# A change to a kernel

A Trainium2 kernel in Tile for eight cores. Each change is traced through the code before it is run; then its result is given, and at the end why.

## The inputs

From the reference program:

~~~python
kernel_name = 'mk_xattn_seq_d1_seqx_r4_c0a098'
~~~

The reference program's inputs, by name, type and shape, before any split over the cores:

~~~text
x: bfloat16 [2, 1024, 256]
ctx_768: bfloat16 [2, 154, 192]
L0_xattn_ln1_g: bfloat16 [256]
L0_xattn_ln1_b: bfloat16 [256]
L0_xattn_ln2_g: bfloat16 [256]
L0_xattn_ln2_b: bfloat16 [256]
L0_xattn_ln3_g: bfloat16 [256]
L0_xattn_ln3_b: bfloat16 [256]
L0_xattn_sa_wq: bfloat16 [256, 1024]
L0_xattn_sa_wk: bfloat16 [256, 1024]
L0_xattn_sa_wv: bfloat16 [256, 1024]
L0_xattn_sa_wo: bfloat16 [1024, 256]
L0_xattn_sa_bo: bfloat16 [256]
L0_xattn_ca_wq: bfloat16 [256, 1024]
L0_xattn_ca_wk: bfloat16 [192, 1024]
L0_xattn_ca_wv: bfloat16 [192, 1024]
L0_xattn_ca_wo: bfloat16 [1024, 256]
L0_xattn_ca_bo: bfloat16 [256]
L0_xattn_ff_w1: bfloat16 [256, 2048]
L0_xattn_ff_b1: bfloat16 [2048]
L0_xattn_ff_w2: bfloat16 [1024, 256]
L0_xattn_ff_b2: bfloat16 [256]
~~~

## The kernel

This version passes the check below.

~~~python
import contextlib
import functools
import concourse.bass as bass
from concourse import masks, mybir
from concourse.kernels.custom_comms.operand import DstId, remote_transfer
from concourse.libnrt import (
    TRN2_NUM_CORES_PER_NODE,
    PhysicalAddress,
    get_dma_mask_from_physical,
    logical_to_physical_core_id,
)
BF = mybir.dt.bfloat16
F32 = mybir.dt.float32
ACT = mybir.ActivationFunctionType
ALU = mybir.AluOpType
NODE = TRN2_NUM_CORES_PER_NODE
CHIP = [list(range(8))]
EPS = 1e-5
NH = 16
VW = 65
KW = 512
CW = KW + 2 * 4 * VW
def input_shard_spec():
    return {
        "x": ("core_a", ("core_b", "hbm"), None),
        "ctx_768": ("core_a", None, None),
    }
@functools.cache
def phys_table(node):
    return tuple(logical_to_physical_core_id(lg, node, trn_type="TRN2") for lg in range(NODE))
@functools.cache
def routes(node, lg, targets):
    ps = phys_table(node)
    per = min(16, min(bin(get_dma_mask_from_physical(ps[lg], ps[t])).count("1") for t in targets)) // len(targets)
    taken, out = 0, []
    for t in targets:
        free = get_dma_mask_from_physical(ps[lg], ps[t]) & ~taken
        mine = [e for e in range(16) if free >> e & 1][:per]
        assert len(mine) == per
        m = sum(1 << e for e in mine)
        taken |= m
        out.append((t, m))
    return tuple(out)
def arms_n():
    return NODE if phys_table(0) == phys_table(1) else 4 * NODE
def send_to(node, lg, targets, sem, src, dst_of):
    ps = phys_table(node)
    res = []
    for t, m in routes(node, lg, targets):
        pa = PhysicalAddress.from_phys(ps[t])
        res.append(
            remote_transfer(
                dst_ids=[DstId(rid=pa.rid, pnc=pa.pnc)],
                dma_engine_mask=m,
                remote_sem=sem,
                src=src,
                dst=dst_of(t),
            )
        )
    return res
def kernel(tc, ins, outs):
    nc = tc.nc
    I = {k.replace("L0_xattn_", ""): v for k, v in ins.items()}
    out = outs[0]
    SYNC = mybir.DependencyInfo(mybir.DependencyClass.Sync, mybir.DependencyReason.DATA)
    ENG = mybir.EngineType
    with (
        tc.sbuf_pool(name="const", bufs=1) as cp,
        tc.sbuf_pool(name="work", bufs=3) as wp,
        tc.psum_pool(name="psc", bufs=2) as pss,
        tc.psum_pool(name="psa", bufs=2) as psa,
        tc.psum_pool(name="psm", bufs=2) as psm,
        contextlib.ExitStack() as stack,
    ):
        x_sb = cp.tile([128, 2, 256], BF, name="x_sb")
        nc.sync.dma_start(out=x_sb[:], in_=I["x"].rearrange("o (t p) d -> p (o t) d", p=128))
        vec1 = cp.tile([4, 128], BF, name="vec1")
        for i, n in enumerate(("ln1_g", "ln1_b")):
            nc.scalar.dma_start(out=vec1[2 * i : 2 * i + 2, :], in_=I[n].rearrange("(a b) -> a b", b=128))
        wqkv = cp.tile([128, 3, 2, 1024], BF, name="wqkv")
        WQ = ("sa_wk", "sa_wq", "sa_wv")
        for lo, hi in ((0, 256), (256, 1024)):
            for j, n in enumerate(WQ):
                nc.sync.dma_start(out=wqkv[:, j, :, lo:hi], in_=I[n].rearrange("(k p) n -> p k n", p=128)[:, :, lo:hi])
        ctx_sb = cp.tile([77, 2, 192], BF, name="ctx_sb")
        cwk = cp.tile([96, 2, 1024], BF, name="cwk")
        cwv = cp.tile([96, 2, 1024], BF, name="cwv")
        vec2 = cp.tile([24, 128], BF, name="vec2")
        bo = cp.tile([128, 3, 256], BF, name="bo")
        wo = cp.tile([128, 8, 256], BF, name="wo")
        cwq = cp.tile([128, 2, 1024], BF, name="cwq")
        cwo = cp.tile([128, 8, 256], BF, name="cwo")
        w1 = cp.tile([128, 2, 2048], BF, name="w1")
        w2 = cp.tile([128, 8, 256], BF, name="w2")
        def late_loads(after):
            dmas = [
                (ctx_sb[:], I["ctx_768"].rearrange("o (t p) d -> p (o t) d", p=77)),
                (cwk[:], I["ca_wk"].rearrange("(k p) n -> p k n", p=96)),
                (cwv[:], I["ca_wv"].rearrange("(k p) n -> p k n", p=96)),
            ]
            for i, n in enumerate(("ln2_g", "ln2_b", "ln3_g", "ln3_b")):
                dmas.append((vec2[2 * i : 2 * i + 2, :], I[n].rearrange("(a b) -> a b", b=128)))
            dmas.append((vec2[8:24, :], I["ff_b1"].rearrange("(a b) -> a b", b=128)))
            for j, n in enumerate(("sa_bo", "ca_bo", "ff_b2")):
                dmas.append((bo[:, j], I[n][:].unsqueeze(0).to_broadcast([128, 256])))
            dmas += [
                (wo[:], I["sa_wo"].rearrange("(k p) n -> p k n", p=128)),
                (cwq[:], I["ca_wq"].rearrange("(k p) n -> p k n", p=128)),
                (cwo[:], I["ca_wo"].rearrange("(k p) n -> p k n", p=128)),
                (w1[:], I["ff_w1"].rearrange("(k p) n -> p k n", p=128)),
                (w2[:], I["ff_w2"].rearrange("(k p) n -> p k n", p=128)),
            ]
            for o, i in dmas:
                d = nc.sync.dma_start(out=o, in_=i)
                tc.add_manual_dep(d.ins, after.ins.name, SYNC, reason="after the exchange starts")
        warm = cp.tile([128, 512], BF, name="warm")
        nc.vector.memset(warm[:], 0.0)
        ident = cp.tile([128, 128], BF, name="ident")
        masks.make_identity(nc, ident[:])
        neghalf = cp.tile([128, 1], F32, name="neghalf")
        nc.gpsimd.memset(neghalf[:], -0.5)
        nc.scalar.preload_act_table(ACT.Exp)
        def ps1(shape, dt=F32):
            return psm.tile(shape, dt, tag="m", name="m")
        def pacc():
            return psa.tile([128, 512], F32, tag="acc", name="acc")
        def psc():
            return pss.tile([128, 2, 512], F32, tag="sc", name="sc")
        vec1T = cp.tile([128, 4], F32, name="vec1T")
        vec2T = cp.tile([128, 24], F32, name="vec2T")
        def ln_stats(src, name):
            st = wp.tile([128, 6], F32, tag="st", name="st")
            nc.vector.bn_stats(out=st[:], in_=src)
            mv = wp.tile([128, 2], F32, tag="mv", name="mv")
            nc.vector.bn_aggr(out=mv[:], in_=st[:])
            ve = wp.tile([128, 1], F32, tag="ve", name="ve")
            nc.vector.tensor_scalar(out=ve[:], in0=mv[:, 1:2], scalar1=EPS, scalar2=None, op0=ALU.add)
            rs = wp.tile([128, 1], F32, tag="rs", name="rs")
            nc.gpsimd.tensor_tensor(out=rs[:], in0=ve[:], in1=neghalf[:], op=ALU.pow)
            xh = wp.tile([128, 256], BF, tag="xh", name="xh")
            nc.vector.tensor_scalar(
                out=xh[:], in0=src, scalar1=mv[:, 0:1], scalar2=rs[:], op0=ALU.subtract, op1=ALU.mult
            )
            return xh
        def ln_T(xh, g, b, hT, col, act=False):
            tp = ps1([128, 2, 128], BF)
            for k in range(2):
                nc.tensor.transpose(tp[:, k], xh[:, k * 128 : k * 128 + 128], ident[:])
            for k in range(2):
                o = hT[:, k, col : col + 128]
                if act:
                    nc.scalar.activation(out=o, in_=tp[:, k], func=ACT.Identity, scale=g[:, k : k + 1], bias=b[:, k : k + 1])
                else:
                    nc.vector.tensor_scalar(out=o, in0=tp[:, k], scalar1=g[:, k : k + 1], scalar2=b[:, k : k + 1],
                                            op0=ALU.mult, op1=ALU.add)
        qT = [cp.tile([128, 2, 256], BF, name=f"qT{c}") for c in range(4)]
        kv = [cp.tile([128, CW], BF, name=f"kv{c}") for c in range(4)]
        kvr = [cp.tile([128, 3, CW], BF, name=f"kvr{c}") for c in range(4)]
        gath = [cp.tile([128, 7, 256], BF, name=f"gath{t}") for t in range(2)]
        hT = cp.tile([128, 2, 256], BF, name="hT")
        def kv_views(ap):
            kt = ap[:, 0:KW].rearrange("p (r n) -> p r n", r=2)
            va = ap[:, KW:CW].rearrange("p (t h e) -> p t h e", t=2, h=4)
            return kt, va
        for c in range(4):
            nc.gpsimd.memset(kv_views(kv[c])[1][:, :, :, 64:65], 1.0)
        v2 = cp.tile([77, 2, NH, VW], BF, name="v2")
        nc.gpsimd.memset(v2[:, :, :, 64:65], 1.0)
        def proj_k(c, j=0, dst=None, eng=None):
            kp = ps1([128, 2, 256]) if j == 0 else pacc()[:].rearrange("p (r n) -> p r n", r=2)
            for r in range(2):
                for k in range(2):
                    lo = c * 256 + r * 128
                    nc.tensor.matmul(kp[:, r], lhsT=wqkv[:, j, k, lo : lo + 128], rhs=hT[:, k],
                                     start=(k == 0), stop=(k == 1))
            if j == 0:
                nc.vector.tensor_copy(out=kv_views(kv[c])[0], in_=kp[:])
            elif c == 0:
                nc.scalar.copy(out=qT[c][:], in_=kp[:])
            else:
                nc.vector.tensor_copy(out=qT[c][:], in_=kp[:])
        def proj_v(c):
            va = kv_views(kv[c])[1]
            vp = ps1([128, 2, 256])
            for t in range(2):
                for k in range(2):
                    nc.tensor.matmul(vp[:, t], lhsT=hT[:, k, t * 128 : t * 128 + 128],
                                     rhs=wqkv[:, 2, k, c * 256 : c * 256 + 256], start=(k == 0), stop=(k == 1))
            src = vp[:].rearrange("p t (h e) -> p t h e", h=4)
            if c == 0:
                return nc.vector.tensor_copy(out=va[:, :, :, 0:64], in_=src)
            return nc.scalar.copy(out=va[:, :, :, 0:64], in_=src)
        ctxT = cp.tile([96, 2, 154], BF, name="ctxT")
        k2T = cp.tile([128, 8, 154], BF, name="k2T")
        def f_vec2():
            vps = ps1([128, 24], BF)
            nc.tensor.transpose(vps[:], vec2[:], ident[0:24, 0:24])
            nc.vector.tensor_copy(out=vec2T[:], in_=vps[:])
        def f_ctxT():
            cps = ps1([96, 2, 2, 78], BF)
            for k in range(2):
                for t in range(2):
                    nc.tensor.transpose(cps[:, k, t, 0:77], ctx_sb[:, t, k * 96 : k * 96 + 96], ident[0:77, 0:77])
            nc.vector.tensor_copy(out=ctxT[:].rearrange("p k (t n) -> p k t n", t=2), in_=cps[:, :, :, 0:77])
        def f_k2(j0, n):
            kp = ps1([128, 3, 154])
            for j in range(n):
                for k in range(2):
                    nc.tensor.matmul(kp[:, j], lhsT=cwk[:, k, (j0 + j) * 128 : (j0 + j) * 128 + 128],
                                     rhs=ctxT[:, k], start=(k == 0), stop=(k == 1))
            nc.vector.tensor_copy(out=k2T[:, j0 : j0 + n], in_=kp[:, 0:n])
        def f_v2(t, h):
            vp = ps1([77, 512])
            for k in range(2):
                nc.tensor.matmul(vp[:], lhsT=ctxT[:, k, t * 77 : t * 77 + 77], rhs=cwv[:, k, h * 512 : h * 512 + 512],
                                 start=(k == 0), stop=(k == 1))
            nc.vector.tensor_copy(out=v2[:, t, h * 8 : h * 8 + 8, 0:64],
                                  in_=vp[:].rearrange("p (h e) -> p h e", e=64))
        class Chunk:
            def __init__(self, qsel, ksel, vsel, part, oT, c):
                self.q, self.k, self.v, self.part, self.oT, self.c = qsel, ksel, vsel, part, oT, c
                self.acc = None
                self.pts = {}
            def qk(self, u, items):
                n = len(items)
                part = self.part
                sc = psc()
                for s, (r, kt) in enumerate(items):
                    for hh in range(2):
                        lo = hh * 64
                        nc.tensor.matmul(sc[0:part, hh, s * 128 : s * 128 + 128],
                                         lhsT=self.k(r, kt)[lo : lo + 64], rhs=self.q(r)[lo : lo + 64],
                                         start=True, stop=True)
                pt = wp.tile([128, 2, 512], BF, tag="pt", name="pt", bufs=12)
                nc.scalar.activation(out=pt[0:part], in_=sc[0:part], func=ACT.Exp, scale=0.125)
                self.pts[u] = (pt, items)
            def pv(self, u, last=False):
                first = self.acc is None
                if first:
                    self.acc = pacc()
                pt, items = self.pts.pop(u)
                for s, (r, kt) in enumerate(items):
                    for hh in range(2):
                        idx = r * 2 + hh
                        nc.tensor.matmul(self.acc[:, idx * VW : idx * VW + VW],
                                         lhsT=pt[0 : self.part, hh, s * 128 : s * 128 + 128], rhs=self.v(r, kt, hh),
                                         start=first, stop=last and s >= len(items) - 2, skip_group_check=True)
                        first = False
            def norm(self):
                a = self.acc[:, 0 : 4 * VW].rearrange("p (h e) -> p h e", e=VW)
                rr = wp.tile([128, 4], F32, tag="r", name="r")
                nc.vector.reciprocal(out=rr[:], in_=a[:, :, 64])
                self.o = wp.tile([128, 256], BF, tag="o", name="o")
                nc.vector.tensor_tensor(
                    out=self.o[:].rearrange("p (h e) -> p h e", e=64), in0=a[:, :, 0:64],
                    in1=rr[:].unsqueeze(2).to_broadcast([128, 4, 64]), op=ALU.mult,
                )
            def trans(self):
                tp = ps1([128, 2, 128], BF)
                for j in range(2):
                    nc.tensor.transpose(tp[:, j], self.o[:, j * 128 : j * 128 + 128], ident[:])
                nc.vector.tensor_copy(out=self.oT[:, 2 * self.c : 2 * self.c + 2], in_=tp[:])
        def self_chunk(t, c, oT):
            def src(kt):
                return kv_views(kv[c][:] if kt < 2 else kvr[c][:, kt // 2 - 1])
            return Chunk(
                lambda r: qT[c][:, r, t * 128 : t * 128 + 128],
                lambda r, kt: src(kt)[0][:, r, (kt % 2) * 128 : (kt % 2) * 128 + 128],
                lambda r, kt, hh: src(kt)[1][:, kt % 2, r * 2 + hh],
                128, oT, c,
            )
        def cross_chunk(c, q2T, oT):
            return Chunk(
                lambda r: q2T[:, 2 * c + r],
                lambda r, kt: k2T[:, 2 * c + r, kt * 77 : kt * 77 + 77],
                lambda r, kt, hh: v2[:, kt, 4 * c + 2 * r + hh],
                77, oT, c,
            )
        def out_proj(oT, w, res, dst):
            ps = ps1([128, 256])
            for j in range(8):
                nc.tensor.matmul(ps[:], lhsT=oT[:, j], rhs=w[:, j], start=(j == 0), stop=(j == 7))
            nc.vector.tensor_tensor(out=dst, in0=ps[:], in1=res, op=ALU.add)
        def T(shape, dt, name):
            return [cp.tile(shape, dt, name=f"{name}{t}") for t in range(2)]
        xb, x1, x1b, x2, x2b = (T([128, 256], F32, n) for n in ("xb", "x1", "x1b", "x2", "x2b"))
        oT, oT2, q2T, fT = (T([128, 8, 128], BF, n) for n in ("oT", "oT2", "q2T", "fT"))
        h2T, h3T = (T([128, 2, 128], BF, n) for n in ("h2T", "h3T"))
        y = T([128, 256], BF, "y")
        ge = [cp.tile([128, 8, 128], F32, name=f"ge{t}") for t in range(2)]
        def p_out1(t):
            nc.gpsimd.tensor_tensor(out=xb[t][:], in0=x_sb[:, t], in1=bo[:, 0], op=ALU.add)
            out_proj(oT[t], wo, xb[t][:], x1[t][:])
        xh2, xh3 = {}, {}
        def p_ln2a(t):
            xh2[t] = ln_stats(x1[t][:], "2")
            nc.gpsimd.tensor_tensor(out=x1b[t][:], in0=x1[t][:], in1=bo[:, 1], op=ALU.add)
        def p_ln2b(t):
            ln_T(xh2[t], vec2T[:, 0:2], vec2T[:, 2:4], h2T[t], 0)
        def p_q2(t, g):
            qp = ps1([128, 4, 128])
            for j in range(4):
                for k in range(2):
                    nc.tensor.matmul(qp[:, j], lhsT=cwq[:, k, (4 * g + j) * 128 : (4 * g + j) * 128 + 128],
                                     rhs=h2T[t][:, k], start=(k == 0), stop=(k == 1))
            nc.vector.tensor_copy(out=q2T[t][:, 4 * g : 4 * g + 4], in_=qp[:])
        def p_out2(t):
            out_proj(oT2[t], cwo, x1b[t][:], x2[t][:])
        def p_ln3a(t):
            xh3[t] = ln_stats(x2[t][:], "3")
            nc.gpsimd.tensor_tensor(out=x2b[t][:], in0=x2[t][:], in1=bo[:, 2], op=ALU.add)
        def p_ln3b(t):
            ln_T(xh3[t], vec2T[:, 4:6], vec2T[:, 6:8], h3T[t], 0)
        fps = {}
        def p_ff1(t, g):
            ps = psc()
            for half, off in ((0, 1024), (1, 0)):
                for j in range(4):
                    m = off + (4 * g + j) * 128
                    for k in range(2):
                        nc.tensor.matmul(ps[:, half, j * 128 : j * 128 + 128], lhsT=w1[:, k, m : m + 128],
                                         rhs=h3T[t][:, k], start=(k == 0), stop=(k == 1))
            fps[t, g] = ps
        def p_gelu(t, g):
            ps = fps[t, g]
            for j in range(4):
                m = 4 * g + j
                nc.scalar.activation(out=ge[t][:, m], in_=ps[:, 0, j * 128 : j * 128 + 128], func=ACT.Gelu,
                                     bias=vec2T[:, 16 + m : 17 + m])
                nc.vector.scalar_tensor_tensor(out=fT[t][:, m], in0=ps[:, 1, j * 128 : j * 128 + 128],
                                               scalar=vec2T[:, 8 + m : 9 + m], in1=ge[t][:, m],
                                               op0=ALU.add, op1=ALU.mult)
        def p_ff2(t):
            ps = ps1([128, 256])
            for m in range(8):
                nc.tensor.matmul(ps[:], lhsT=fT[t][:, m], rhs=w2[:, m], start=(m == 0), stop=(m == 7))
            nc.vector.tensor_tensor(out=y[t][:], in0=ps[:], in1=x2b[t][:], op=ALU.add)
        LOC = [(r, kt) for kt in range(2) for r in range(2)]
        REM = [[(r, kt) for kt in (2 * i, 2 * i + 1) for r in range(2)] for i in (1, 2, 3)]
        S = {(t, c): self_chunk(t, c, oT[t]) for t in range(2) for c in range(4)}
        X = {(t, c): cross_chunk(c, q2T[t], oT2[t]) for t in range(2) for c in range(4)}
        for t in range(2):
            nc.gpsimd.memset(gath[t][:], 0.0)
        cc = stack.enter_context(
            tc.collective(replica_groups=CHIP, shared_outs=[k[:] for k in kvr + gath], sems=6)
        )
        order = tc.manual_schedule(engines={ENG.PE, ENG.Activation})
        with order:
            wps = psc()
            for i in range(9):
                nc.tensor.matmul(wps[:, 0], lhsT=warm[:, 0:128], rhs=warm[:], start=True, stop=True)
            vps = ps1([128, 4], BF)
            nc.tensor.transpose(vps[:], vec1[:], ident[0:4, 0:4])
            nc.vector.tensor_copy(out=vec1T[:], in_=vps[:])
            xh = [ln_stats(x_sb[:, t], "1") for t in range(2)]
            ln_T(xh[0], vec1T[:, 0:2], vec1T[:, 2:4], hT, 0)
            ln_T(xh[1], vec1T[:, 0:2], vec1T[:, 2:4], hT, 128, act=True)
            gate = None
            pend = []
            for c in range(4):
                for part in range(3):
                    if part == 0:
                        proj_k(c)
                    elif part == 1:
                        proj_k(c, 1)
                    else:
                        g = proj_v(c)
                        if c == 2:
                            gate = g
                        pend += [(0, c), (1, c)]
                    if part != 1 and (c or part == 2) and part != 2 and pend:
                        k = pend.pop(0)
                        S[k].qk(0, LOC)
                    elif part == 2 and c and pend:
                        k = pend.pop(0)
                        S[k].qk(0, LOC)
            for k in pend:
                S[k].qk(0, LOC)
        late_loads(gate)
        for arm in tc.SwitchCoreId([ENG.Pool], n=arms_n()):
            lg, node = arm.logical, arm.node_id_4 & 1
            base = lg - lg % 4
            targets = tuple(base + (lg + d) % 4 for d in (1, 2, 3))
            for c in range(4):
                cc.remote_dma_fused(
                    send_to(node, lg, targets, cc.sems[c].sem, kv[c][:], lambda t: kvr[c][:, (lg - t - 1) % 4])
                )
        for c in range(4):
            cc.wait_inc(cc.sems[c], 15, acquire=[kvr[c][:]])
        fill0 = [f_ctxT, f_vec2] + [lambda j=j, n=n: f_k2(j, n) for j, n in ((0, 3), (3, 3), (6, 2))]
        fill0 += [lambda t=t, h=h: f_v2(t, h) for t in range(2) for h in range(2)]
        fill1 = [lambda: p_out1(0), lambda: p_ln2a(0), None, None, lambda: p_ln2b(0), lambda: p_q2(0, 0), lambda: p_q2(0, 1)]
        fills = {(0, 1, 1): fill0, (1, 1, 1): fill1}
        with tc.manual_schedule(engines={ENG.PE, ENG.Activation}):
            units = [(t, c, u) for t in range(2) for c in range(4) for u in (1, 2, 3)]
            queue = []
            trans = []
            def finish_unit(i):
                t, c, u = units[i]
                ch = S[t, c]
                if u == 1:
                    ch.pv(0)
                ch.pv(u, last=(u == 3))
                if u == 3:
                    ch.norm()
                    trans.append((i + 1, ch))
                while trans and trans[0][0] <= i:
                    trans.pop(0)[1].trans()
            for i, (t, c, u) in enumerate(units):
                S[t, c].qk(u, REM[u - 1])
                queue += fills.pop((t, c, u), [])
                if i >= 2:
                    finish_unit(i - 2)
                if queue:
                    f = queue.pop(0)
                    if f:
                        f()
            for f in queue:
                if f:
                    f()
            X[0, 0].qk(0, LOC)
            finish_unit(len(units) - 2)
            X[0, 1].qk(0, LOC)
            finish_unit(len(units) - 1)
            def cross_done(t, c):
                X[t, c].pv(0, last=True)
                X[t, c].norm()
            cross_done(0, 0)
            X[0, 2].qk(0, LOC)
            for _, ch in trans:
                ch.trans()
            p_out1(1)
            p_ln2a(1)
            cross_done(0, 1)
            X[0, 3].qk(0, LOC)
            X[0, 0].trans()
            cross_done(0, 2)
            X[0, 1].trans()
            cross_done(0, 3)
            X[0, 2].trans()
            p_ln2b(1)
            p_q2(1, 0)
            p_q2(1, 1)
            X[0, 3].trans()
            X[1, 0].qk(0, LOC)
            X[1, 1].qk(0, LOC)
            p_out2(0)
            p_ln3a(0)
            cross_done(1, 0)
            X[1, 2].qk(0, LOC)
            cross_done(1, 1)
            X[1, 3].qk(0, LOC)
            X[1, 0].trans()
            p_ln3b(0)
            cross_done(1, 2)
            X[1, 1].trans()
            cross_done(1, 3)
            p_ff1(0, 0)
            p_gelu(0, 0)
            X[1, 2].trans()
            p_ff1(0, 1)
            p_gelu(0, 1)
            X[1, 3].trans()
            p_out2(1)
            p_ln3a(1)
            p_ff2(0)
            p_ln3b(1)
            for g in range(2):
                p_ff1(1, g)
                p_gelu(1, g)
            p_ff2(1)
        def gather(t):
            for arm in tc.SwitchCoreId([ENG.Pool], n=arms_n()):
                lg, node = arm.logical, arm.node_id_4 & 1
                r, root = lg % 8, lg - lg % 8
                if r:
                    for tt in t:
                        cc.remote_dma_fused(
                            send_to(node, lg, (root,), cc.sems[4 + tt].sem, y[tt][:], lambda _: gath[tt][:, r - 1])
                        )
                else:
                    cc.wait_entry_barrier(synchronizes=[gath[tt][:] for tt in t])
                    for tt in t:
                        cc.wait_inc(cc.sems[4 + tt], 3 * 16 + 4 * 8, acquire=[gath[tt][:]])
            for tt in t:
                o = out.rearrange("b (c t p) d -> t p (b c) d", t=2, p=128)[tt]
                nc.sync.dma_start(out=o[:, 0], in_=y[tt][:])
                nc.sync.dma_start(out=o[:, 1:8], in_=gath[tt][:])
        gather((0, 1))
~~~

## The check

Each version is built for the chip and then run in the instruction-level simulator with its race detector on. The run must end, and the outputs must be finite and agree with the reference within bounds. A version can fail by a data race, a semaphore race, a deadlock, NaN or inf, wrong values, a read of memory that it has not written, or a refusal by the build. The simulator fills memory that was never written with NaN and refuses most reads of bytes that still belong to an earlier tile. Tile gives a tile its slot at its first write; tiles of one tag take their slots in the order in which the code first writes them, while other ready work may be reordered; a deadlock over slots is found when the kernel is built.

## Change 1, to the kernel above

~~~diff
--- before.py
+++ after.py
@@ -344,6 +344,7 @@
         cc = stack.enter_context(
             tc.collective(replica_groups=CHIP, shared_outs=[k[:] for k in kvr + gath], sems=6)
         )
+        CH = [(0, 0), (1, 0), (0, 1), (0, 2), (1, 1), (0, 3), (1, 2), (1, 3)]
         order = tc.manual_schedule(engines={ENG.PE, ENG.Activation})
         with order:
             wps = psc()
@@ -365,7 +366,7 @@
                         proj_k(c, 1)
                     else:
                         g = proj_v(c)
-                        if c == 2:
+                        if c == 3:
                             gate = g
                         pend += [(0, c), (1, c)]
                     if part != 1 and (c or part == 2) and part != 2 and pend:
@@ -376,6 +377,8 @@
                         S[k].qk(0, LOC)
             for k in pend:
                 S[k].qk(0, LOC)
+            S[CH[0]].pv(0)
+            S[CH[1]].pv(0)
         late_loads(gate)
         for arm in tc.SwitchCoreId([ENG.Pool], n=arms_n()):
             lg, node = arm.logical, arm.node_id_4 & 1
@@ -390,25 +393,25 @@
         fill0 = [f_ctxT, f_vec2] + [lambda j=j, n=n: f_k2(j, n) for j, n in ((0, 3), (3, 3), (6, 2))]
         fill0 += [lambda t=t, h=h: f_v2(t, h) for t in range(2) for h in range(2)]
         fill1 = [lambda: p_out1(0), lambda: p_ln2a(0), None, None, lambda: p_ln2b(0), lambda: p_q2(0, 0), lambda: p_q2(0, 1)]
-        fills = {(0, 1, 1): fill0, (1, 1, 1): fill1}
+        fills = {(1, 1): fill0, (6, 2): fill1}
         with tc.manual_schedule(engines={ENG.PE, ENG.Activation}):
-            units = [(t, c, u) for t in range(2) for c in range(4) for u in (1, 2, 3)]
+            units = [(i, u) for i in range(8) for u in (1, 2, 3)]
             queue = []
             trans = []
             def finish_unit(i):
-                t, c, u = units[i]
-                ch = S[t, c]
-                if u == 1:
-                    ch.pv(0)
+                n, u = units[i]
+                ch = S[CH[n]]
+                if u == 2 and 0 < n < 7:
+                    S[CH[n + 1]].pv(0)
                 ch.pv(u, last=(u == 3))
                 if u == 3:
                     ch.norm()
                     trans.append((i + 1, ch))
                 while trans and trans[0][0] <= i:
                     trans.pop(0)[1].trans()
-            for i, (t, c, u) in enumerate(units):
-                S[t, c].qk(u, REM[u - 1])
-                queue += fills.pop((t, c, u), [])
+            for i, (n, u) in enumerate(units):
+                S[CH[n]].qk(u, REM[u - 1])
+                queue += fills.pop((n, u), [])
                 if i >= 2:
                     finish_unit(i - 2)
                 if queue:
~~~

### Trace

1. Hunks in diff order.
 - A new list `CH` fixes the chunk order over `S`: indices 0 to 7 are (0,0), (1,0), (0,1), (0,2), (1,1), (0,3), (1,2), (1,3).
 - `gate` becomes `proj_v(3)`'s copy instead of `proj_v(2)`'s; it orders the late loads on the sync queue.
 - `S[CH[0]].pv(0)` and `S[CH[1]].pv(0)` are added at the end of the first schedule block (tag `acc` in `psa`, tag `pt`).
 - The `fills` keys become (1,1) and (6,2). They touch `ctxT`, `k2T`, `v2`, and for `fill1` `oT[0]`, `x1[0]`, `h2T[0]`, `q2T[0]`.
 - `units` becomes (chunk number, u), and `pv(0)` of chunk n+1 moves to the finish of chunk n at u=2. `oT` is written in a new order.

2. Is each name in `CH` a real chunk, each once? `S` holds t in 0..1 and c in 0..3. The eight entries cover t=0 with c=0,1,2,3 at indices 0, 2, 3, 5 and t=1 with c=0,1,2,3 at indices 1, 4, 6, 7. None is doubled or missing.

3. The gate. `late_loads(gate)` makes each sync DMA depend on `after.ins`. For c=3 `proj_v` returns `nc.scalar.copy(...)`, the same kind of object as for c=2. Could that copy wait on a late load? It needs `vp`, hence `hT` and `wqkv`, both loaded earlier. The added `pv(0)` calls read only `pt`, `kv[0]` and no late tile. No cycle arises from this hunk.

4. Prelude `pv(0)`. The first reader of `kv[0]`'s V part is now in the first block. `proj_v(0)` copies columns 0:64 of each head, and `memset(kv_views(kv[c])[1][:, :, :, 64:65], 1.0)` writes the ones column; both come earlier in the code. The `pt` tiles of (0,0) and (1,0) were written by their `qk(0, LOC)`, since the loop pops both at c=1, before the new lines. All bytes read there have a writer.

5. Are two `acc` slots enough? The first block's four `proj_k(c, 1)` tiles are released by the `qT` copies. Then CH0 and CH1 take both slots.
 - Finish of unit (0,2): `0 < n` is false, so no new tile.
 - Finish of (0,3): `norm` reads CH0's accumulator, and its slot can be freed.
 - Finish of (1,2): `S[CH[2]].pv(0)` takes that slot while CH1 is live, giving two.
 - Finish of (1,3): CH1 normed. Finish of (2,2): CH3 opens. The middle trips repeat this.
 - Finish of (6,2): CH7 opens after CH5's norm. At n=7 nothing opens.
 
 The cross chunks' `pv` calls begin after CH7's norm. No slot cycle on `acc`.

6. Accumulation flags. `first` is true only where `self.acc is None`, so each chunk's `pv(0)` issues one `start=True` matmul in its own bank. The Trainium skill's PSUM page says that such a matmul clears the bits of its whole bank on the quadrants written, so the other three column groups overwrite on first touch and later units add. The two open chunks hold separate banks, because each `pacc` tile is a full 2 KiB bank. `pv(0)` precedes `pv(1)` for every chunk: chunk n+1's comes at (n,2) for n=1..6, and CH0's and CH1's in the prelude.

7. Tag `pt`, 12 slots. After the first block 8 LOC tiles were written and 2 consumed, leaving 6. Units 0, 1 and 2 raise this to 9 before `finish_unit(0)` frees one; each later trip adds one and frees at least one. The peak of 9 is below 12.

8. `fill0` timing. (1,1) is unit 3, and the old key (0,1,1) was also unit 3. The nine entries pop on trips 3 to 11. So the queue is empty from trip 12.

9. `fill1` timing. Key (6,2) is unit 6*3+1 = 19. Its first entry is `p_out1(0)`, which runs `out_proj(oT[0], wo, ...)`: `lhsT=oT[:, j]` for j=0..7. Are all of `oT[0]`'s eight columns written by then? The writers are the `trans` calls of t=0 chunks: `out=self.oT[:, 2 * self.c : 2 * self.c + 2]`. The last is (0,3) at index 5, columns 6:8.
 - Chunk 5's units are 15, 16, 17. `finish_unit(17)` runs on trip 19, calls `norm`, and does `trans.append((18, ch))`.
 - In the same call `while trans and trans[0][0] <= i` tests 18 <= 17, which is false. No transpose.
 - Still on trip 19, `if queue: f = queue.pop(0)` pops `p_out1(0)`, because step 8 left the queue empty and `queue += fills.pop(...)` came just before.
 - Trip 20 runs `finish_unit(18)`: 18 <= 18, and only now is `ch.trans()` for (0,3) called.

10. Does something rescue the read? The old schedule finished unit 11 on trip 13, transposed on trip 14 and popped `p_out1(0)` on trip 15, so its margin was one trip. The new one is a trip short. Tile tracks dependencies in the order in which code issues accesses, and PE is in a `manual_schedule`, so the matmuls with j=6 and j=7 stay ahead of the transposes. The later `tensor_copy` into columns 6:8 is then a write after a read, ordered behind it, hence neither a race nor a hang.

11. What lies in `oT[0][:, 6:8]` at that time? `oT` comes from `T(...)` in the `const` pool with `bufs=1` and a name of its own, so there is no earlier content, and no memset touches it. The columns were never written, so the simulator has NaN there. The j=6 matmul reads them as stationary operand, on every core and every schedule.

12. Remaining places. `fill1`'s seven entries take trips 19 to 23 and the drain loop, so `q2T[0]` is written before `X[0, 0].qk(0, LOC)`. `oT[1]` is complete before `p_out1(1)`: CH6's transpose comes within trips and CH7's through `for _, ch in trans`. The exchange, its semaphore counts and `gather` are unchanged.

13. Weighing. Gate, accumulator slots, `pt` slots and flags hold. The certain fault is `p_out1(0)` reading columns 6 and 7 of `oT[0]` one trip before `trans` of (0,3) writes them. The forecast is a failure as a read of never-written memory. The NaN it would carry into `x1[0]` and the output is the consequence, and NaN is the nearest alternative label.

Verdict before the run: it reads memory that it has not written, or goes out of bounds (chance of passing: 3 in 100).

### Result

The version read memory that it had not written, or went out of bounds.

~~~text
concourse.bass_interp.WorkerFailure: Worker process crashed during simulation: 1 (exit code 1), 2 (exit code 1), 4 (exit code 1), 5 (exit code 1), 6 (exit code 1), 7 (exit code 1), 8 (exit code 1)
Worker 1 raised RuntimeError: Attempt to read data for sbuf tensor oT0_176 (id: 52) accessed memory that's uninitialized
(The other workers' errors are in this exception's `raised`, and on stderr.)
~~~

## Trying a fix

Steps 9 to 11 found this fault: `oT0_176` in the message is `oT[0]`, whose columns 6:8 `p_out1(0)` reads on trip 19. The key `(6, 2)` set it off. A repair must pop it no earlier than trip 20, after `finish_unit(18)`; key `(6, 3)` does.

~~~diff
--- before.py
+++ after.py
@@ -394,5 +394,5 @@
         fill0 += [lambda t=t, h=h: f_v2(t, h) for t in range(2) for h in range(2)]
         fill1 = [lambda: p_out1(0), lambda: p_ln2a(0), None, None, lambda: p_ln2b(0), lambda: p_q2(0, 0), lambda: p_q2(0, 1)]
-        fills = {(1, 1): fill0, (6, 2): fill1}
+        fills = {(1, 1): fill0, (6, 3): fill1}
         with tc.manual_schedule(engines={ENG.PE, ENG.Activation}):
             units = [(i, u) for i in range(8) for u in (1, 2, 3)]
~~~

Unit (6, 3) is trip 20. There `finish_unit(18)` transposes (0,3) before the queue is popped, so all eight columns have writers. Four entries of `fill1` then take trips 20 to 23, and the last three drain before `X[0, 0].qk(0, LOC)` needs `q2T[0]`. No tile is added. The remaining risk is a second fault in the new chunk order that the first one hid; the slot counts of `acc` and `pt` speak against it. Chance of passing: 93 in 100.

The patched version passed the check.

The run confirms that the read is gone and that no second fault appears in the new chunk order; the patched version was not run on a chip. The patch cures the fault: it keeps the new chunk order and starts `fill1` one trip later than the change did. "A repair must pop it no earlier than trip 20" is too strong: `trans.append((i, ch))` would transpose (0,3) on trip 19, before the pop, and is another place to mend.

## Why change 1 failed

The rule comes from the code and the check: bytes must be written before they are read, in the order in which the code issues the accesses. Before the change, `p_out1(0)` was popped on trip 15, after the transpose on trip 14.

A chip would be harmed (not run): the code issues the copy into those columns after the matmuls, so they would multiply whatever SBUF held and put it into `x1[0]`.

The trace in hindsight. Step 9 decided it, with step 11 showing that nothing else writes the columns first. Both hold. Step 3 is wrong in one detail: `hT` is not loaded but computed by `ln_T` from `x_sb` and `vec1`, which are loaded earlier, so its conclusion on the gate is unaffected. The run of the failing version settles that the unwritten read is reported before any NaN is seen downstream, which step 13 kept as its alternative. The patched version keeps the new order, the gate and the prelude `pv(0)` calls, so its pass agrees with what steps 3 to 7 conclude about them together, though no run tested one of them alone.

To carry over. When a change reorders the chunks of a software-pipelined loop and re-keys the filler work, recompute the trip on which each filler is popped and the trip on which the last producer of its operand is issued, including the delay of deferred steps such as `trans`.
